# Placement of the high/low operand split of a batch's first tile in the attention phase (ScalarE and VectorE step order)

A Trainium2 kernel in raw Bass, reviewed for correctness before it was run.

## The reference

~~~python
import numpy as np
import jax
import jax.numpy as jnp
def _softmax(x, axis=-1):
    return jax.nn.softmax(x, axis=axis)
def _gelu(x):
    return jax.nn.gelu(x, approximate=True)
def _silu(x):
    return jax.nn.silu(x)
def _sigmoid(x):
    return jax.nn.sigmoid(x)
def _layernorm(x, axis=-1, eps=1e-05):
    m = jnp.mean(x, axis=axis, keepdims=True)
    v = jnp.var(x, axis=axis, keepdims=True)
    return (x - m) / jnp.sqrt(v + eps)
def _scatter_add(tgt, idx, src, axis=0):
    return tgt.at[idx].add(src)
def _segment_sum(src, seg, n):
    return jax.ops.segment_sum(src, seg, n)
kernel_name = 'mk_xattn_ffn_d1_seqx_r2_4ff449'
def setup_inputs(seed: int=0):
    np.random.seed(seed)
    _w = jnp.asarray
    def _rec_inputs():
        import jax
        import jax.numpy as jnp
        _rk = jax.random.key(seed)
        x = -7.109e-05 + 0.9999 * jax.random.normal(jax.random.fold_in(_rk, 1), (4, 1024, 1024), jnp.float32)
        _lenS = 1024 - jax.random.randint(jax.random.fold_in(_rk, 7), (4,), 0, max(1, 1024 // 4) + 1, jnp.int32)
        _lenS2 = 1024 - jax.random.randint(jax.random.fold_in(_rk, 8), (4,), 0, max(1, 1024 // 4) + 1, jnp.int32)
        _ctx_2048P = jax.random.normal(jax.random.fold_in(_rk, 11), (4, 16, 1024), jnp.float32)
        _ctx_2048c = jax.random.dirichlet(jax.random.fold_in(_rk, 511), 0.3 * jnp.ones((16,), jnp.float32), (4, 1024))
        _ctx_2048t = jnp.einsum('bsk,bkd->bsd', _ctx_2048c, _ctx_2048P)
        _ctx_2048t = _ctx_2048t * jax.lax.rsqrt(jnp.mean(jnp.square(_ctx_2048t)) + 1e-12) * 0.953939
        ctx_2048 = -3.05549e-07 + 0.0199987 * (_ctx_2048t + 0.3 * jax.random.normal(jax.random.fold_in(_rk, 611), (4, 1024, 1024), jnp.float32))
        return (x, ctx_2048)
    x, ctx_2048 = _rec_inputs()
    def _L0_xattn_setup():
        import jax, jax.numpy as jnp
        import numpy as np
        FP8_MAX = 448.0
        ACT_EPS = 0.0001
        W_EPS = 1e-06
        BLK = 128
        def quant_dequant_act_1x128(x):
            E, M, K = x.shape
            xb = x.reshape(E, M, K // BLK, BLK)
            amax = jnp.max(jnp.abs(xb), axis=-1, keepdims=True)
            safe = jnp.maximum(amax, ACT_EPS)
            q = (xb * (FP8_MAX / safe)).astype(jnp.float8_e4m3fn)
            return (q.astype(jnp.float32) * (safe / FP8_MAX)).reshape(E, M, K)
        def quant_dequant_weight_128x128(w):
            E, N, K = w.shape
            wb = w.reshape(E, N // BLK, BLK, K // BLK, BLK)
            amax = jnp.max(jnp.abs(wb), axis=(2, 4), keepdims=True)
            safe = jnp.maximum(amax, W_EPS)
            q = (wb * (FP8_MAX / safe)).astype(jnp.float8_e4m3fn)
            return (q.astype(jnp.float32) * (safe / FP8_MAX)).reshape(E, N, K)
        key = jax.random.key(seed)
        kx, kw = jax.random.split(key)
        E, M, K, N = (8, 2048, 1024, 1024)
        x = jax.random.normal(kx, (E, M, K), dtype=jnp.float32)
        weight = jax.random.normal(kw, (E, N, K), dtype=jnp.float32) * 0.02
        return {'x': x, 'weight': weight}
    _L0_xattn_all = _L0_xattn_setup()
    _L0_xattn_in = {k: v for k, v in _L0_xattn_all.items() if k in ()}
    del _L0_xattn_all
    def _L0_ffn_setup():
        import jax, jax.numpy as jnp
        import numpy as np
        B, S, H = (2, 1024, 1024)
        E, G, TKG, K = (32, 8, 4, 8)
        I, SI = (512, 1024)
        ROUTED_SCALE = 2.5
        def _moe_forward(hidden_states, router_w, router_bias, w_gate, w_up, w_down, sw_gate, sw_up, sw_down):
            x = hidden_states.reshape(-1, H)
            T = x.shape[0]
            logits = x.astype(jnp.float32) @ router_w.astype(jnp.float32)
            scores = jax.nn.sigmoid(logits)
            scores_grouped = (scores + router_bias).reshape(T, G, E // G)
            top2, _ = jax.lax.top_k(scores_grouped, 2)
            group_scores = top2.sum(-1)
            _, top_groups = jax.lax.top_k(group_scores, TKG)
            mask = jnp.ones((T, G), bool).at[jnp.arange(T)[:, None], top_groups].set(False)
            masked = jnp.where(mask[:, :, None], 0.0, scores_grouped).reshape(T, E)
            _, top_k_index = jax.lax.top_k(masked, K)
            tkw = jnp.take_along_axis(scores, top_k_index, axis=-1)
            tkw = tkw / tkw.sum(-1, keepdims=True)
            tkw = (tkw * ROUTED_SCALE).astype(hidden_states.dtype)
            flat_idx = top_k_index.reshape(-1)
            sort_idx = jnp.argsort(flat_idx)
            xs = jnp.repeat(x, K, axis=0)[sort_idx]
            group_sizes = jnp.bincount(flat_idx, length=E).astype(jnp.int32)
            gate = jax.lax.ragged_dot(xs, w_gate, group_sizes)
            up = jax.lax.ragged_dot(xs, w_up, group_sizes)
            down = jax.lax.ragged_dot(jax.nn.silu(gate) * up, w_down, group_sizes)
            unsort = jnp.argsort(sort_idx)
            routed = (down[unsort].reshape(T, K, H) * tkw[..., None]).sum(axis=1)
            shared = jax.nn.silu(x @ sw_gate) * (x @ sw_up) @ sw_down
            return (routed + shared).reshape(hidden_states.shape)
        key = jax.random.key(seed)
        ks = jax.random.split(key, 9)
        def w(k, shape, fan_in):
            return jax.random.normal(k, shape, jnp.float32) / np.float32(np.sqrt(fan_in))
        return dict(hidden_states=jax.random.normal(ks[0], (B, S, H), jnp.float32), router_w=w(ks[1], (H, E), H), router_bias=jnp.zeros((E,), jnp.float32), w_gate=w(ks[2], (E, H, I), H), w_up=w(ks[3], (E, H, I), H), w_down=w(ks[4], (E, I, H), I), sw_gate=w(ks[5], (H, SI), H), sw_up=w(ks[6], (H, SI), H), sw_down=w(ks[7], (SI, H), SI))
    _L0_ffn_all = _L0_ffn_setup()
    _L0_ffn_in = {k: v for k, v in _L0_ffn_all.items() if k in ('router_w', 'router_bias', 'w_gate', 'w_up', 'w_down', 'sw_gate', 'sw_up', 'sw_down')}
    del _L0_ffn_all
    return {'x': x, 'ctx_2048': ctx_2048, 'L0_ffn_router_w': _L0_ffn_in['router_w'], 'L0_ffn_router_bias': _L0_ffn_in['router_bias'], 'L0_ffn_w_gate': _L0_ffn_in['w_gate'], 'L0_ffn_w_up': _L0_ffn_in['w_up'], 'L0_ffn_w_down': _L0_ffn_in['w_down'], 'L0_ffn_sw_gate': _L0_ffn_in['sw_gate'], 'L0_ffn_sw_up': _L0_ffn_in['sw_up'], 'L0_ffn_sw_down': _L0_ffn_in['sw_down']}
def reference(x, ctx_2048, L0_ffn_router_w, L0_ffn_router_bias, L0_ffn_w_gate, L0_ffn_w_up, L0_ffn_w_down, L0_ffn_sw_gate, L0_ffn_sw_up, L0_ffn_sw_down):
    import jax
    import jax.numpy as jnp
    def _L0_xattn_ref(x, weight):
        import jax, jax.numpy as jnp
        import numpy as np
        FP8_MAX = 448.0
        ACT_EPS = 0.0001
        W_EPS = 1e-06
        BLK = 128
        def quant_dequant_act_1x128(x):
            E, M, K = x.shape
            xb = x.reshape(E, M, K // BLK, BLK)
            amax = jnp.max(jnp.abs(xb), axis=-1, keepdims=True)
            safe = jnp.maximum(amax, ACT_EPS)
            q = (xb * (FP8_MAX / safe)).astype(jnp.float8_e4m3fn)
            return (q.astype(jnp.float32) * (safe / FP8_MAX)).reshape(E, M, K)
        def quant_dequant_weight_128x128(w):
            E, N, K = w.shape
            wb = w.reshape(E, N // BLK, BLK, K // BLK, BLK)
            amax = jnp.max(jnp.abs(wb), axis=(2, 4), keepdims=True)
            safe = jnp.maximum(amax, W_EPS)
            q = (wb * (FP8_MAX / safe)).astype(jnp.float8_e4m3fn)
            return (q.astype(jnp.float32) * (safe / FP8_MAX)).reshape(E, N, K)
        xq = quant_dequant_act_1x128(x)
        wq = quant_dequant_weight_128x128(weight)
        return jnp.einsum('emk,enk->emn', xq, wq)
    def _L0_ffn_ref(hidden_states, router_w, router_bias, w_gate, w_up, w_down, sw_gate, sw_up, sw_down):
        import jax, jax.numpy as jnp
        import numpy as np
        B, S, H = (2, 1024, 1024)
        E, G, TKG, K = (32, 8, 4, 8)
        I, SI = (512, 1024)
        ROUTED_SCALE = 2.5
        def _moe_forward(hidden_states, router_w, router_bias, w_gate, w_up, w_down, sw_gate, sw_up, sw_down):
            x = hidden_states.reshape(-1, H)
            T = x.shape[0]
            logits = x.astype(jnp.float32) @ router_w.astype(jnp.float32)
            scores = jax.nn.sigmoid(logits)
            scores_grouped = (scores + router_bias).reshape(T, G, E // G)
            top2, _ = jax.lax.top_k(scores_grouped, 2)
            group_scores = top2.sum(-1)
            _, top_groups = jax.lax.top_k(group_scores, TKG)
            mask = jnp.ones((T, G), bool).at[jnp.arange(T)[:, None], top_groups].set(False)
            masked = jnp.where(mask[:, :, None], 0.0, scores_grouped).reshape(T, E)
            _, top_k_index = jax.lax.top_k(masked, K)
            tkw = jnp.take_along_axis(scores, top_k_index, axis=-1)
            tkw = tkw / tkw.sum(-1, keepdims=True)
            tkw = (tkw * ROUTED_SCALE).astype(hidden_states.dtype)
            flat_idx = top_k_index.reshape(-1)
            sort_idx = jnp.argsort(flat_idx)
            xs = jnp.repeat(x, K, axis=0)[sort_idx]
            group_sizes = jnp.bincount(flat_idx, length=E).astype(jnp.int32)
            gate = jax.lax.ragged_dot(xs, w_gate, group_sizes)
            up = jax.lax.ragged_dot(xs, w_up, group_sizes)
            down = jax.lax.ragged_dot(jax.nn.silu(gate) * up, w_down, group_sizes)
            unsort = jnp.argsort(sort_idx)
            routed = (down[unsort].reshape(T, K, H) * tkw[..., None]).sum(axis=1)
            shared = jax.nn.silu(x @ sw_gate) * (x @ sw_up) @ sw_down
            return (routed + shared).reshape(hidden_states.shape)
        return _moe_forward(hidden_states, router_w, router_bias, w_gate, w_up, w_down, sw_gate, sw_up, sw_down)
    x = x + _L0_xattn_ref(_layernorm(x, axis=-1), ctx_2048)
    x = x + _L0_ffn_ref(_layernorm(x, axis=-1), L0_ffn_router_w, L0_ffn_router_bias, L0_ffn_w_gate, L0_ffn_w_up, L0_ffn_w_down, L0_ffn_sw_gate, L0_ffn_sw_up, L0_ffn_sw_down)
    return x
_drawn_inputs = setup_inputs
def setup_inputs(seed=0):
    import zlib
    import numpy as np
    out = dict(_drawn_inputs(seed))
    spreads = {'L0_ffn_router_bias': (0.0, 0.1)}
    factors = {}
    for name, (base, spread) in spreads.items():
        noise = np.random.default_rng([zlib.crc32(name.encode()), seed]).standard_normal(out[name].shape)
        drawn = base * np.exp(spread * noise) if base else spread * noise
        out[name] = jnp.asarray(drawn.astype(out[name].dtype))
    for name, factor in factors.items():
        out[name] = (out[name] * factor).astype(out[name].dtype)
    return out
~~~

## The kernel before

This version passed the check below.

Parts that the change does not touch are left out, as marked.

~~~python
import concourse.bass as bass
from concourse import mybir
from contextlib import ExitStack
F32 = mybir.dt.float32
F32R = mybir.dt.float32r
BF16 = mybir.dt.bfloat16
I32 = mybir.dt.int32
U32 = mybir.dt.uint32
ALU = mybir.AluOpType
ACT = mybir.ActivationFunctionType
AX_X = mybir.AxisListType.X
RMAX = bass.bass_isa.ReduceOp.max
P = 128
B, S, H = 4, 1024, 1024
T = B * S
TT = T // P
BT = S // P
KB = H // P
E, G, TOPG, TOPK = 32, 8, 4, 8
EG = E // G
I = 512
IB = I // P
SH = 2
LN_EPS, ACT_EPS, W_EPS, FP8_MAX = 1e-5, 1e-4, 1e-6, 448.0
ROUTED_SCALE = 2.5
SHT = SH * TT
RT = (T * TOPK + (P - 1) * E) // P + 1
NT = SHT + RT
LT = NT + 3
NE = SH + E
CH = KB * I
PARTS = 4
CP = CH // PARTS
MT = 3 * P
MAGIC = 1.5 * 2.0 ** 23
LOG2E, LN2_HI, LN2_LO = 1.4426950408889634, 0.693145751953125, 1.42860677e-06
EXP_C = [1.0, 1 / 2, 1 / 6, 1 / 24, 1 / 120, 1 / 720, 1 / 5040]
TAKEN = -3.0e38
ROUTE_STEPS = 20
COUNT_TILE = 14
COUNT_PAIR = COUNT_TILE // 2
assert NT % 2 == 0 and NT <= MT - 1 and IB * H == CH
def xattn_moe_program(nc, x, ctx_in, router_w, router_b, w_gate, w_up, w_down, sw_gate, sw_up, sw_down, out):
    x_rows = x.rearrange("b s h -> (b s) h")
    ctx_rows = ctx_in.rearrange("b s h -> (b s) h")
    tokens = nc.dram_tensor("tokens", [T + P, H], F32, kind="Internal").ap()
    slots = nc.dram_tensor("slots", [P * LT, 2], I32, kind="Internal").ap()
    tile_sets = nc.dram_tensor("tile_sets", [2, MT], I32, kind="Internal").ap()
    with ExitStack() as stack:
        def sb(name, shape, dt=F32):
            return stack.enter_context(nc.sbuf_tensor(name, shape, dt))
        def sem(name):
            return stack.enter_context(nc.semaphore(name))
        w_hi = sb("w_hi", [P, 3, CH], F32R)
        w_lo = sb("w_lo", [P, 3, CH], F32R)
        w_raw = sb("w_raw", [P, 3, CH])
        xT_hi = sb("xT_hi", [P, KB, P], F32R)
        xT_lo = sb("xT_lo", [P, KB, P], F32R)
        hT_hi = sb("hT_hi", [P, IB, P], F32R)
        hT_lo = sb("hT_lo", [P, IB, P], F32R)
# ... lines 61 to 98 left out
        bank = [stack.enter_context(nc.psum_tensor(f"bank{n}", [P, 512], F32)) for n in range(8)]
# ... lines 100 to 120 left out
        s_back = sem("s_back")
        s_qT = sem("s_qT")
        s_qhi = sem("s_qhi")
        s_qlo = sem("s_qlo")
        s_prod = sem("s_prod")
        s_x1 = sem("s_x1")
        s_root = sem("s_root")
# ... lines 128 to 169 left out
        block = stack.enter_context(nc.Block())
        v3 = lambda ap, a, b: ap.rearrange("p (a b) -> p a b", a=a, b=b)
        ctxT_hi = w_hi.rearrange("p c n -> p (c n)")[:, CH:CH + KB * S].rearrange("p (k n) -> p k n", k=KB)
        ctxT_lo = w_lo.rearrange("p c n -> p (c n)")[:, CH:CH + KB * S].rearrange("p (k n) -> p k n", k=KB)
        wide = lambda n: scr[:, n, :]
        NP = TT * TOPK
# ... lines 176 to 187 left out
        def ring(buf, t):
            at = ((t.q * 2 + t.off % 4) % 4) * H
            return buf[:, bass.ds(at, H)]
        class At:
            def __init__(self, b, q, off):
                self.bv, self.bo = b
                self.q, self.off = q, off
                self.n = off % 2
            def lag(self, n):
                return At((self.bv, self.bo), self.q, self.off - n)
            def next_batch(self):
                return At((self.bv, self.bo + 1), self.q, self.off)
            def real(self):
                return not isinstance(self.bv, int) or 0 <= self.bo * BT + self.off < TT
            def count(self, per=1, more=0):
                return self.bv * (BT * per) + self.q * (2 * per) + ((self.bo * BT + self.off) * per + more)
            def half(self, per, more=0):
                return self.bv * (BT // 2 * per) + self.q * per + ((self.bo * (BT // 2) + self.off // 2) * per + more)
            def batch(self, per, more=0):
                return self.bv * per + ((self.bo + self.off // BT) * per + more)
            def within(self, per):
                return self.q * (2 * per) + (self.off % BT) * per
        def after(eng, s, n):
            if not isinstance(n, int) or n > 0:
                eng.wait_ge(s, n)
# ... lines 213 to 227 left out
        def _(sp):
            sp.dma_start(rw[:], router_w.rearrange("(k p) e -> p k e", p=P)).then_inc(s_rw, 16)
            sp.dma_start(bias[:], router_b.partition_broadcast(P)).then_inc(s_rw, 16)
            def loads(t):
                c = t.next_batch()
                if c.real():
                    after(sp, s_cround, c.count(1, -3))
                    sp.sem_inc(s_passed)
                    after(sp, s_cin[c.n], c.half(16))
                    sp.sem_inc(s_passed)
                    sp.dma_start(ring(cin, c), ctx_rows[bass.ds(c.count(P), P), :]).then_inc(s_cin[c.n], 16)
                if t.real():
                    after(sp, s_x1, t.count(1, -3))
                    sp.sem_inc(s_passed)
                    after(sp, s_xin[t.n], t.half(16))
                    sp.sem_inc(s_passed)
                    sp.dma_start(ring(xin, t), x_rows[bass.ds(t.count(P), P), :]).then_inc(s_xin[t.n], 16)
# ... lines 245 to 247 left out
            for s in range(SH):
                for c, src in enumerate((sw_gate, sw_up, sw_down)):
                    if s == 0:
                        sp.wait_ge(*((s_cround, TT), (s_x1, TT), (s_qT, 2 * TT))[c])
                    else:
                        sp.wait_ge(s_wlo, PARTS * (3 * (s - 1) + c + 1))
# ... lines 254 to 263 left out
        def _(pool):
# ... lines 265 to 292 left out
            def pool_step(t):
                c = t.next_batch()
                if c.real():
                    pool.wait_ge(s_amax, c.count(1, 1))
                    after(pool, s_cinv, c.count(1, -1))
                    pool.sem_inc(s_passed)
                    pool.partition_all_reduce(amax_all[c.n][:], amax_c[:], P, RMAX).then_inc(s_amax_all, 1)
                c = c.lag(1)
                if c.real():
                    row = ring(cin, c)
# ... lines 303 to 305 left out
                    pool.wait_ge(s_csum, c.count(1, 1))
                    after(pool, s_cT, c.count(1))
                    pool.sem_inc(s_passed)
                    pool.tensor_tensor(cq[:], row, cstep, ALU.subtract).then_inc(s_cround, 1)
                z = t.lag(3)
                if z.real():
                    pool.wait_ge(s_norm, z.count(1, 1))
                    pool.sem_inc(s_passed)
                    pool.dma_start(tokens[bass.ds(z.count(P), P), :], wide(1)).then_inc(s_norm_st, 16)
                if t.real():
                    pool.wait_ge(s_scaled, t.count(1, 1))
                    pool.tensor_tensor(quot[t.n], quot[t.n], step, ALU.add).then_inc(s_zq, 1)
                    pool.wait_ge(s_zq, t.count(1, 1))
                    pool.tensor_tensor(quot[t.n], quot[t.n], step, ALU.subtract).then_inc(s_round, 1)
                z = t.lag(2)
                if z.real():
                    pool.wait_ge(s_x1, z.count(1, 1))
# ... lines 323 to 358 left out
            pool.wait_ge(s_norm_st, 16 * TT)
            for n in range(2):
                pool.wait_ge(s_idx_g[n], 16)
                gather(n)
            pool.wait_ge(s_gath[0], 16)
            load_idx(idx_g[0], 2, s_idx_g[0])
            first = ROUTE_STEPS // 2 + 1
            with pool.Fori(0, first) as it:
                for n in range(2):
                    tile_step(it, n)
            pool.wait_ge(s_sets, 1)
            for d in range(2):
                with nc.allow_non_contiguous_dma(reason="three values per partition"):
                    pool.dma_start(tile_sets[d:d + 1, :].rearrange("a (c p) -> p (a c)", p=P), set_i[:, d, :]).then_inc(s_meta_st, 16)
            pool.wait_ge(s_meta_st, 32)
            pool.dma_start(tile_row[:, :, SHT:MT], tile_sets[:, SHT:MT].rearrange("(o d) m -> o d m", o=1)).then_inc(s_meta, 16)
            pool.wait_ge(s_slots, 1)
            with pool.Fori(0, TT // 2) as i:
                for h in range(2):
                    after(pool, s_slot_st, i * (32 * TOPK) + h * (16 * TOPK))
                    pool.tensor_copy(stage_rows[:], slot_rows[:, bass.ds(i * (2 * TOPK) + h * TOPK, TOPK)]).then_inc(s_stage, 1)
                    pool.tensor_copy(stage_picks[:], picks.rearrange("p n two -> p (n two)")[:, bass.ds(i * (4 * TOPK) + h * (2 * TOPK), 2 * TOPK)]).then_inc(s_stage, 1)
                    pool.wait_ge(s_stage, i * 4 + (2 * h + 2))
                    pool.sem_inc(s_passed)
                    for k in range(TOPK):
                        pool.indirect_dma_start(out=slots[:, :], out_offset=bass.IndirectOffsetOnAxis(ap=stage_rows[:, k:k + 1].bitcast(U32), axis=0),
                                                in_=stage_picks[:, 2 * k:2 * k + 2], in_offset=None).then_inc(s_slot_st, 16)
                    tile_step(i + first, h)
            with pool.Fori(first + TT // 2, SHT // 2 - 2) as it:
                for n in range(2):
                    tile_step(it, n)
            pool.wait_ge(s_slot_st, 16 * TOPK * TT)
            pairs = pool.value_load(pairs_i[0:1, 0:1], min_val=SHT // 2 + 1, max_val=NT // 2)
            with pool.Fori(SHT // 2 - 2, NT // 2) as it:
                with pool.If(it < pairs):
                    for n in range(2):
                        tile_step(it, n)
            for s, more in ((s_add[0], 0), (s_add[1], 0), (s_idx_g[0], 32), (s_idx_g[1], 16), (s_idx_s[0], 16), (s_idx_s[1], 16), (s_gath[0], 16), (s_gath[1], 16)):
                pool.wait_ge(s, pairs * 16 + more)
                pool.sem_inc(s_passed)
        @block.scalar
        def _(act):
            def root(k, t):
                act.wait_ge(s_var[k], t.count(1, 1))
                act.activation(sd[k][:], sm[k][:, 0:1], ACT.Sqrt).then_inc(s_sqrt[k], 1)
            def context_hi(t, h):
                after(act, s_prod, t.batch(2 * BT, h - 1))
                after(act, s_cqT, t.batch(BT, BT // 2 * (h + 1)))
                for k in range(KB):
                    for i in range(4 * h, 4 * h + 4):
                        ins = act.activation(ctxT_hi[:, k, i * P:(i + 1) * P], qT[:, (i * KB + k) * P:(i * KB + k + 1) * P],
                                             ACT.Copy, scale=cscale[:, i * KB + k:i * KB + k + 1])
                    ins.then_inc(s_chi, 1)
            def context_quotient(c):
                if c.real():
                    act.wait_ge(s_cinv, c.count(1, 1))
                    for k in range(KB):
                        part = ring(cin, c)[:, k * P:(k + 1) * P]
                        ins = act.activation(part, part, ACT.Copy, scale=cinv[:, 1, k:k + 1])
                    ins.then_inc(s_cquot, 1)
            def act_step(t):
                c = t.next_batch()
                if t.real():
                    root(0, t)
                z = t.lag(3)
                if z.real():
                    act.wait_ge(s_root, z.count(1, 1))
                    after(act, s_norm_st, z.count(16))
                    after(act, s_nT, z.count(2))
                    act.activation(wide(1), row_out_t[z.n], ACT.Identity, bias=sm[1][:, 5:6], scale=sm[1][:, 4:5]).then_inc(s_norm, 1)
                if c.off != 0:
                    context_quotient(c)
                z = t.lag(1)
                if z.real():
                    after(act, s_prod, z.count(2))
                    for h in range(2):
                        act.wait_ge(s_qT, z.count(2, h + 1))
                        act.activation(xT_hi[:, 4 * h:4 * h + 4, :], v3(bank[h][:], 4, P), ACT.Copy).then_inc(s_qhi, 1)
                z = t.lag(4)
                if z.real():
                    act.wait_ge(s_logit, z.count(1, 1))
                    act.activation(wide(0)[:, bass.ds(z.count(E), E)], bank[4][:, 0:E], ACT.Copy).then_inc(s_logit_s, 1)
                z = t.lag(3)
                if z.real():
                    after(act, s_logit, z.count(1))
                    for h in range(2):
                        act.wait_ge(s_nT, z.count(2, h + 1))
                        act.activation(wide(2)[:, h * 512:(h + 1) * 512], bank[2 + h][:], ACT.Copy).then_inc(s_nTs, 1)
                z = c.lag(2)
                if z.real():
                    act.wait_ge(s_cT, z.count(1, 1))
                    after(act, s_clo, z.batch(2 * KB))
                    act.activation(qT[:, bass.ds(z.within(H), H)], bank[5][:].bitcast(BF16), ACT.Copy).then_inc(s_cqT, 1)
                if t.real() and t.off == 1:
                    context_hi(t, 1)
                z = t.lag(2)
                if z.real():
                    root(1, z)
                if t.real():
                    act.wait_ge(s_round, t.count(1, 1))
                    for k in range(KB):
                        ins = act.activation(quot[t.n][:, k * P:(k + 1) * P], quot[t.n][:, k * P:(k + 1) * P], ACT.Copy, scale=qscale[t.n][:, 2, k:k + 1])
                    ins.then_inc(s_back, 1)
                if t.real() and t.off == 0:
                    context_hi(t, 0)
                if c.off == 0:
                    context_quotient(c)
            phase_a(act, act_step)
            def split_hi(c, loaded):
                act.wait_ge(s_raw[c], loaded)
                for s in range(PARTS):
                    part = slice(s * CP, (s + 1) * CP)
                    act.activation(w_hi[:, c, part], w_raw[:, c, part], ACT.Copy).then_inc(s_whi, 1)
            def gathered_hi(k):
                for c in range(2):
                    act.wait_ge(s_xT, k * 2 + (c + 1))
                    act.activation(xT_hi[:, 4 * c:4 * c + 4, :], v3(bank[c][:], 4, P), ACT.Copy).then_inc(s_xhi, 1)
            split_hi(0, 16)
            act.wait_ge(s_prod, 2 * TT)
            for c in (1, 2):
                split_hi(c, 16)
            gathered_hi(0)
            def tile(it, n):
                t = it * 2 + n
                last = act.value_load(tile_row[0:1, 1, bass.ds(t, 1)], min_val=0, max_val=1)
                set_no = act.value_load(tile_row[0:1, 0, bass.ds(t, 1)], min_val=0, max_val=NE - 1)
                act.wait_ge(s_gate, t + 1)
                act.wait_ge(s_h, t * 2)
                act.activation(silu[:], bank[2][:], ACT.Silu).then_inc(s_silu, 1)
                with act.If(last > 0):
                    split_hi(0, set_no * 16 + 32)
                for u in range(2):
                    act.wait_ge(s_hT, t * 2 + (u + 1))
                    act.activation(hT_hi[:, 2 * u:2 * u + 2, :], v3(bank[5][:, 0:256], 2, P), ACT.Copy).then_inc(s_hhi, 1)
                act.wait_ge(s_up, t * 2 + 2)
                gathered_hi(t + 1)
                with act.If(last > 0):
                    split_hi(1, set_no * 16 + 32)
                    act.wait_ge(s_down, t * 2 + 2)
                    split_hi(2, set_no * 16 + 32)
                for c in range(2):
                    act.wait_ge(s_down, t * 2 + (c + 1))
                    if c == 0:
                        act.wait_ge(s_idx_s[n], it * 16 + 16)
                        if n == 0:
                            act.wait_ge(s_add[0], it * 16)
                        else:
                            act.wait_ge(s_add[1], it * 16)
                    act.activation(row_out_t[n][:, c * 512:(c + 1) * 512], bank[6 + c][:], ACT.Copy,
                                   scale=idx_s[n][:, 1:2].bitcast(F32)).then_inc(s_y, 1)
            with act.Fori(0, SHT // 2) as it:
                for n in range(2):
                    tile(it, n)
            act.wait_ge(s_meta, 16)
            pairs = act.value_load(pairs_i[0:1, 0:1], min_val=SHT // 2 + 1, max_val=NT // 2)
            with act.Fori(SHT // 2, NT // 2) as it:
                with act.If(it < pairs):
                    for n in range(2):
                        tile(it, n)
        @block.vector
        def _(v):
            chain = [None, 0, 0]
            def start(s, before):
                chain[:] = [s, before, 0]
            def link(ins):
                chain[2] += 1
                ins.then_inc(chain[0], 1)
                v.wait_ge(chain[0], chain[1] + chain[2])
            def moments(src, k):
                v.bn_stats(stats[k][:, 0, :], src[:, 0:512])
                link(v.bn_stats(stats[k][:, 1, :], src[:, 512:1024]))
                v.sem_inc(s_passed)
                link(v.bn_aggr(mv[k][:], stats[k].rearrange("p a b -> p (a b)")))
                v.tensor_scalar(sm[k][:, 0:1], mv[k][:, 1:2], LN_EPS, None, ALU.add).then_inc(s_var[k], 1)
            def inverse_root(k):
                m = sm[k]
                link(v.reciprocal(m[:, 1:2], sd[k][:]))
                link(v.scalar_tensor_tensor(m[:, 2:3], m[:, 1:2], m[:, 0:1], m[:, 1:2], ALU.mult, ALU.mult))
                link(v.tensor_scalar(m[:, 3:4], m[:, 2:3], -0.5, 1.5, ALU.mult, ALU.add))
                link(v.tensor_tensor(m[:, 4:5], m[:, 3:4], m[:, 1:2], ALU.mult))
            def rounding_step(dst, src):
                link(v.tensor_scalar(dst.bitcast(U32), src.bitcast(U32), 0x7F800000, None, ALU.bitwise_and))
                return v.tensor_scalar(dst, dst, 2.0 ** -6, 1.5 * 2.0 ** 20, ALU.max, ALU.mult)
            K_CS, K_C, K_Q, K_P, K_R = 1, 2, 13, 2, 4
            def context_lo(t, h):
                for k in range(KB):
                    v.wait_ge(s_chi, t.batch(2 * KB, KB * h + k + 1))
                    for i in range(4 * h, 4 * h + 4):
                        ins = v.scalar_tensor_tensor(ctxT_lo[:, k, i * P:(i + 1) * P], qT[:, (i * KB + k) * P:(i * KB + k + 1) * P],
                                                     cscale[:, i * KB + k:i * KB + k + 1], ctxT_hi[:, k, i * P:(i + 1) * P].bitcast(F32),
                                                     ALU.mult, ALU.subtract)
                    ins.then_inc(s_clo, 1)
            def context_scales(c):
                if c.real():
                    start(s_dve_ctx, c.count(K_C))
                    v.wait_ge(s_amax_all, c.count(1, 1))
                    link(v.tensor_scalar(cinv[:, 0, :], amax_all[c.n][:], W_EPS, None, ALU.max))
                    link(v.reciprocal(cinv[:, 1, :], cinv[:, 0, :]))
                    v.tensor_scalar(cscale[:, bass.ds(c.within(KB), KB)], cinv[:, 0, :], 1.0 / FP8_MAX, None, ALU.mult)
                    v.tensor_scalar(cinv[:, 1, :], cinv[:, 1, :], FP8_MAX, None, ALU.mult).then_inc(s_cinv, 1)
                    assert chain[2] == K_C, chain
            def dve_step(t):
                c = t.next_batch()
                if c.real():
                    v.wait_ge(s_cin[c.n], c.half(16, 16))
                    after(v, s_amax_all, c.count(1))
                    v.tensor_reduce(amax_c[:], v3(ring(cin, c), KB, P), AX_X, ALU.max, apply_absolute_value=True).then_inc(s_amax, 1)
                z = c.lag(1)
                if z.real():
                    start(s_dve_cs, z.count(K_CS))
                    v.wait_ge(s_cquot, z.count(1, 1))
                    after(v, s_cround, z.count(1))
                    rounding_step(cstep, ring(cin, z)).then_inc(s_cstep, 1)
                    assert chain[2] == K_CS, chain
                if t.real():
                    start(s_dve_q, t.count(K_Q))
                    v.wait_ge(s_xin[t.n], t.half(16, 16))
                    moments(ring(xin, t), 0)
                    mine = list(chain)
                if c.off != 0:
                    context_scales(c)
                z = t.lag(3)
                if z.real():
                    start(s_dve_r, z.count(K_R))
                    v.wait_ge(s_sqrt[1], z.count(1, 1))
                    after(v, s_norm, z.count(1))
                    inverse_root(1)
                    v.scalar_tensor_tensor(sm[1][:, 5:6], mv[1][:, 0:1], -1.0, sm[1][:, 4:5], ALU.mult, ALU.mult).then_inc(s_root, 1)
                    assert chain[2] == K_R, chain
                if t.real():
                    chain[:] = mine
                    q, qs = quot[t.n], qscale[t.n]
                    v.wait_ge(s_sqrt[0], t.count(1, 1))
                    inverse_root(0)
                    after(v, s_qT, t.count(2, -2))
                    link(v.tensor_scalar(q, ring(xin, t), mv[0][:, 0:1], sm[0][:, 4:5], ALU.subtract, ALU.mult))
                    link(v.tensor_reduce(amax[:], v3(q, KB, P), AX_X, ALU.max, apply_absolute_value=True))
                    link(v.tensor_scalar(qs[:, 0, :], amax[:], ACT_EPS, None, ALU.max))
                    link(v.reciprocal(qs[:, 1, :], qs[:, 0, :]))
                    v.tensor_scalar(qs[:, 1, :], qs[:, 1, :], FP8_MAX, None, ALU.mult)
                    link(v.tensor_scalar(qs[:, 2, :], qs[:, 0, :], 1.0 / FP8_MAX, None, ALU.mult))
                    link(v.tensor_tensor(v3(q, KB, P), v3(q, KB, P), qs[:, 1, :].unsqueeze(2).to_broadcast([P, KB, P]), ALU.mult))
                    after(v, s_round, t.count(1))
                    rounding_step(step, q).then_inc(s_scaled, 1)
                    assert chain[2] == K_Q, chain
                z = t.lag(2)
                if z.real():
                    after(v, s_x1_st[z.n], z.half(16))
                    after(v, s_norm, z.count(1, -1))
                    for h in range(2):
                        cols = slice(h * 512, (h + 1) * 512)
                        v.wait_ge(s_prod, z.count(2, h + 1))
                        ins = v.tensor_tensor(row_out_t[z.n][:, cols], bank[6 + h][:], ring(xin, z)[:, cols], ALU.add)
                    ins.then_inc(s_x1, 1)
                y = t.lag(1)
                if y.real():
                    for h in range(2):
                        v.wait_ge(s_qhi, y.count(2, h + 1))
                        v.tensor_tensor(xT_lo[:, 4 * h:4 * h + 4, :], v3(bank[h][:], 4, P),
                                        xT_hi[:, 4 * h:4 * h + 4, :].bitcast(F32), ALU.subtract).then_inc(s_qlo, 1)
                if t.real() and t.off == 1:
                    context_lo(t, 1)
                if z.real():
                    start(s_dve_p, z.count(K_P))
                    v.wait_ge(s_x1, z.count(1, 1))
                    after(v, s_root, z.count(1))
                    moments(row_out_t[z.n], 1)
                    assert chain[2] == K_P, chain
                if t.real() and t.off == 0:
                    context_lo(t, 0)
                if c.off == 0:
                    context_scales(c)
            v.wait_ge(s_const, 18)
            phase_a(v, dve_step)
            def split_lo(c, parts, before):
                for s in parts:
                    part = slice(s * CP, (s + 1) * CP)
                    v.wait_ge(s_whi, before + (c * PARTS + s + 1))
                    v.tensor_tensor(w_lo[:, c, part], w_raw[:, c, part], w_hi[:, c, part].bitcast(F32), ALU.subtract).then_inc(s_wlo, 1)
            def gathered_lo(k):
                for c in range(2):
                    v.wait_ge(s_xhi, k * 2 + (c + 1))
                    v.tensor_tensor(xT_lo[:, 4 * c:4 * c + 4, :], v3(bank[c][:], 4, P),
                                    xT_hi[:, 4 * c:4 * c + 4, :].bitcast(F32), ALU.subtract).then_inc(s_xlo, 1)
            def tile(it, n):
                t = it * 2 + n
                early = isinstance(t, int)
                if not early:
                    last = v.value_load(tile_row[0:1, 1, bass.ds(t, 1)], min_val=0, max_val=1)
                    set_no = v.value_load(tile_row[0:1, 0, bass.ds(t, 1)], min_val=0, max_val=NE - 1)
                    with v.If(last > 0):
                        split_lo(0, range(0, PARTS // 2), set_no * (3 * PARTS) + 3 * PARTS)
                v.wait_ge(s_silu, t + 1)
                for u in range(2):
                    cols = slice(256 * u, 256 * u + 256)
                    v.wait_ge(s_up, t * 2 + (u + 1))
                    v.tensor_tensor(hid[:, cols], bank[3 + u][:, 0:256], silu[:, cols], ALU.mult).then_inc(s_h, 1)
                    v.wait_ge(s_hhi, t * 2 + (u + 1))
                    v.tensor_tensor(hT_lo[:, 2 * u:2 * u + 2, :], v3(bank[5][:, 0:256], 2, P),
                                    hT_hi[:, 2 * u:2 * u + 2, :].bitcast(F32), ALU.subtract).then_inc(s_hlo, 1)
                gathered_lo(t + 1)
                if not early:
                    with v.If(last > 0):
                        split_lo(0, range(PARTS // 2, PARTS), set_no * (3 * PARTS) + 3 * PARTS)
                        for c in (1, 2):
                            split_lo(c, range(PARTS), set_no * (3 * PARTS) + 3 * PARTS)
                    v.sem_inc(s_passed)
            tte = lambda n: wide(n).rearrange("p (i e) -> p i e", e=E)
            eti = lambda n: wide(n).rearrange("p (e i) -> p e i", i=TT)
            four = wide(1).rearrange("p (q m) -> p q m", m=EG)
            q4 = lambda n, m: wide(n)[:, 256 * m:256 * m + 256]
            def scores_1():
                start(s_dve, 0)
                v.wait_ge(s_logit_s, TT)
                v.wait_ge(s_rw, 32)
                v.wait_ge(s_norm_st, 16 * TT)
                link(v.tensor_scalar(wide(0), wide(0), -80.0, 80.0, ALU.max, ALU.min))
                link(v.tensor_scalar(wide(1), wide(0), -LOG2E, MAGIC, ALU.mult, ALU.add))
                link(v.tensor_scalar(wide(1), wide(1), MAGIC, None, ALU.subtract))
                link(v.scalar_tensor_tensor(wide(2), wide(1), -LN2_HI, wide(0), ALU.mult, ALU.subtract))
                link(v.scalar_tensor_tensor(wide(2), wide(1), -LN2_LO, wide(2), ALU.mult, ALU.add))
                link(v.tensor_scalar(wide(3), wide(2), EXP_C[-1], None, ALU.mult))
# ... lines 681 to 737 left out
            def counts():
                v.wait_ge(s_count, 4)
                for c in range(2):
                    last = v.tensor_copy(wide(2)[:, 512 * c:512 * c + 512], bank[4 + c][:])
                link(last)
                for c in range(2):
                    last = v.tensor_tensor(wide(0)[:, 512 * c:512 * c + 512], bank[2 + c][:], wide(2)[:, 512 * c:512 * c + 512], ALU.subtract)
                last.then_inc(s_counted, 1)
                v.wait_ge(s_counted, 1)
            def places_1():
# ... lines 748 to 752 left out
                link(v.tensor_tensor_scan(ef[:, 4, :], ef[:, 3, :], ef[:, 2, :], 0.0, ALU.mult, ALU.add))
                link(v.tensor_tensor(ef[:, 5, :], ef[:, 4, :], ef[:, 2, :], ALU.subtract))
                link(v.tensor_scalar(ef[:, 6, :], ef[:, 5, :], float(SHT), float(P), ALU.add, ALU.mult))
                link(v.tensor_scalar(ef[:, 7, :], ef[:, 4, :], float(SHT), None, ALU.add))
# ... lines 757 to 771 left out
            def tables():
# ... lines 773 to 788 left out
                v.tensor_copy(set_i[:, 0, :], tile_c[:, 0, :])
                v.tensor_tensor(set_i[:, 1, :], tile_c[:, 1, :], tile_c[:, 0, :], ALU.subtract).then_inc(s_sets, 1)
            split_lo(0, range(PARTS), 0)
            gathered_lo(0)
# ... lines 793 to 832 left out
        def _(pe):
# ... lines 834 to 843 left out
            def pe_step(t):
                z = t.lag(1)
                if z.real():
                    pe.wait_ge(s_back, z.count(1, 1))
                    after(pe, s_qlo, z.count(2))
                    for c in range(2):
                        transposes(bank[c], quot[z.n], c, s_qT)
                y = t.lag(3)
                if y.real():
                    pe.wait_ge(s_norm, y.count(1, 1))
                    after(pe, s_nTs, y.count(2))
                    for c in range(2):
                        transposes(bank[2 + c], wide(1), c, s_nT)
                y = t.lag(4)
                if y.real():
                    pe.wait_ge(s_nTs, y.count(2, 2))
                    after(pe, s_logit_s, y.count(1))
                    for k in range(KB):
                        last = pe.matmul(bank[4][:, 0:E], wide(2)[:, k * P:(k + 1) * P], rw[:, k, :], start=k == 0, stop=k == KB - 1)
                    last.then_inc(s_logit, 1)
                if z.real():
                    pe.wait_ge(s_qlo, z.count(2, 2))
                    after(pe, s_x1, z.count(1))
                for h in range(2):
                    if z.real():
                        cols = slice(512 * h, 512 * h + 512)
                        for k in range(KB):
                            pe.wait_ge(s_clo, z.batch(2 * KB, KB * h + k + 1))
                            last = products(bank[6 + h][:], (xT_hi[:, k, :], xT_lo[:, k, :]),
                                            (ctxT_hi[:, k, cols], ctxT_lo[:, k, cols]), k == 0, k == KB - 1)
                        last.then_inc(s_prod, 1)
                    c = t.next_batch().lag(1)
                    if h == 0 and c.real():
                        pe.wait_ge(s_cround, c.count(1, 1))
                        after(pe, s_cqT, c.count(1))
                        for k in range(KB):
                            last = pe.transpose(bank[5][:].bitcast(BF16)[:, k * P:(k + 1) * P], cq[:, k * P:(k + 1) * P], ident_b[:])
                        last.then_inc(s_cT, 1)
            phase_a(pe, pe_step)
            def count_picks():
                pe.wait_ge(s_sel, 1)
                pe.wait_ge(s_hlo, 2 * COUNT_TILE + 2)
                for n, m in ((2, tri), (4, ones)):
                    for c in range(2):
                        pe.matmul(bank[n + c][:], m[:], sel_e[:, 512 * c:512 * c + 512], start=True, stop=True).then_inc(s_count, 1)
                pe.wait_ge(s_counted, 1)
            def gathered(n, k, rows):
                pe.wait_ge(s_gath[n], rows)
                for c in range(2):
                    transposes(bank[c], row_in_t[n], c, s_xT)
            w_of = lambda c, n: tuple(w[:, c, :].rearrange("p (k n) -> p k n", n=n) for w in (w_hi, w_lo))
            pe.wait_ge(s_qlo, 2 * TT)
            gathered(0, 0, 16)
            def tile(it, n):
# ... lines 898 to 902 left out
                for k in range(KB):
                    last = products(bank[2][:], (xT_hi[:, k, :], xT_lo[:, k, :]), (hi[:, k, :], lo[:, k, :]), k == 0, k == KB - 1)
                last.then_inc(s_gate, 1)
                pe.wait_ge(s_wlo, set_no * (3 * PARTS) + 2 * PARTS)
                hi, lo = w_of(1, I)
                def hidden(u):
                    pe.wait_ge(s_h, t * 2 + (u + 1))
                    pe.wait_ge(s_hlo, t * 2 + u)
                    for m in range(2):
                        last = pe.transpose(bank[5][:, m * P:(m + 1) * P], hid[:, (2 * u + m) * P:(2 * u + m + 1) * P], ident[:])
                    last.then_inc(s_hT, 1)
                for u in range(2):
                    cols = slice(256 * u, 256 * u + 256)
                    for k in range(KB):
                        if u == 1 and k == KB - 2:
                            hidden(0)
                        last = products(bank[3 + u][:, 0:256], (xT_hi[:, k, :], xT_lo[:, k, :]),
                                        (hi[:, k, cols], lo[:, k, cols]), k == 0, k == KB - 1)
                    last.then_inc(s_up, 1)
# ... lines 922 to 926 left out
                for u in range(2):
                    pe.wait_ge(s_hlo, t * 2 + (u + 1))
                    for h in range(2):
                        cols = slice(512 * h, 512 * h + 512)
                        for m in (2 * u, 2 * u + 1):
                            last = products(bank[6 + h][:], (hT_hi[:, m, :], hT_lo[:, m, :]),
                                            (hi[:, m, cols], lo[:, m, cols]), m == 0, m == IB - 1)
                        if u == 1:
# ... lines 935 to 950 left out
_INS = ['x', 'ctx_2048', 'L0_ffn_router_w', 'L0_ffn_router_bias', 'L0_ffn_w_gate', 'L0_ffn_w_up', 'L0_ffn_w_down',
        'L0_ffn_sw_gate', 'L0_ffn_sw_up', 'L0_ffn_sw_down']
def kernel(**inputs):
# ... lines 954 to 959 left out
    for name in _INS:
        a = _np.ascontiguousarray(inputs[name])
        arrays[f"in_{name}_dram"] = a
        args.append(nc.dram_tensor(f"in_{name}_dram", a.shape, _mybir.dt.from_np(a.dtype), kind="ExternalInput").ap())
    args.append(nc.dram_tensor("out_0_dram", (T + P, H), F32, kind="ExternalOutput").ap())
# ... lines 965 to 968 left out
~~~

## The change

In the attention phase each step splits the previous tile's transposed activations into `xT_hi` on ScalarE and `xT_lo` on VectorE before the products run. The change puts the two halves of that split into helpers, `operand_hi` and `operand_lo`. On the second step of every batch (`t.off == 1`) both helpers run at the head of the step, ahead of the layer-norm and context work. The first tile of a batch then reaches TensorE sooner, while every other step keeps the old order.

~~~diff
--- before.py
+++ after.py
@@ -415,10 +415,18 @@
                     for k in range(KB):
                         part = ring(cin, c)[:, k * P:(k + 1) * P]
                         ins = act.activation(part, part, ACT.Copy, scale=cinv[:, 1, k:k + 1])
                     ins.then_inc(s_cquot, 1)
+            def operand_hi(z):
+                if z.real():
+                    after(act, s_prod, z.count(2))
+                    for h in range(2):
+                        act.wait_ge(s_qT, z.count(2, h + 1))
+                        act.activation(xT_hi[:, 4 * h:4 * h + 4, :], v3(bank[h][:], 4, P), ACT.Copy).then_inc(s_qhi, 1)
             def act_step(t):
                 c = t.next_batch()
+                if t.off == 1:
+                    operand_hi(t.lag(1))
                 if t.real():
                     root(0, t)
                 z = t.lag(3)
                 if z.real():
@@ -427,14 +435,10 @@
                     after(act, s_nT, z.count(2))
                     act.activation(wide(1), row_out_t[z.n], ACT.Identity, bias=sm[1][:, 5:6], scale=sm[1][:, 4:5]).then_inc(s_norm, 1)
                 if c.off != 0:
                     context_quotient(c)
-                z = t.lag(1)
-                if z.real():
-                    after(act, s_prod, z.count(2))
-                    for h in range(2):
-                        act.wait_ge(s_qT, z.count(2, h + 1))
-                        act.activation(xT_hi[:, 4 * h:4 * h + 4, :], v3(bank[h][:], 4, P), ACT.Copy).then_inc(s_qhi, 1)
+                if t.off != 1:
+                    operand_hi(t.lag(1))
                 z = t.lag(4)
                 if z.real():
                     act.wait_ge(s_logit, z.count(1, 1))
                     act.activation(wide(0)[:, bass.ds(z.count(E), E)], bank[4][:, 0:E], ACT.Copy).then_inc(s_logit_s, 1)
@@ -556,10 +560,18 @@
                     link(v.reciprocal(cinv[:, 1, :], cinv[:, 0, :]))
                     v.tensor_scalar(cscale[:, bass.ds(c.within(KB), KB)], cinv[:, 0, :], 1.0 / FP8_MAX, None, ALU.mult)
                     v.tensor_scalar(cinv[:, 1, :], cinv[:, 1, :], FP8_MAX, None, ALU.mult).then_inc(s_cinv, 1)
                     assert chain[2] == K_C, chain
+            def operand_lo(z):
+                if z.real():
+                    for h in range(2):
+                        v.wait_ge(s_qhi, z.count(2, h + 1))
+                        v.tensor_tensor(xT_lo[:, 4 * h:4 * h + 4, :], v3(bank[h][:], 4, P),
+                                        xT_hi[:, 4 * h:4 * h + 4, :].bitcast(F32), ALU.subtract).then_inc(s_qlo, 1)
             def dve_step(t):
                 c = t.next_batch()
+                if t.off == 1:
+                    operand_lo(t.lag(1))
                 if c.real():
                     v.wait_ge(s_cin[c.n], c.half(16, 16))
                     after(v, s_amax_all, c.count(1))
                     v.tensor_reduce(amax_c[:], v3(ring(cin, c), KB, P), AX_X, ALU.max, apply_absolute_value=True).then_inc(s_amax, 1)
@@ -609,14 +621,10 @@
                         cols = slice(h * 512, (h + 1) * 512)
                         v.wait_ge(s_prod, z.count(2, h + 1))
                         ins = v.tensor_tensor(row_out_t[z.n][:, cols], bank[6 + h][:], ring(xin, z)[:, cols], ALU.add)
                     ins.then_inc(s_x1, 1)
-                y = t.lag(1)
-                if y.real():
-                    for h in range(2):
-                        v.wait_ge(s_qhi, y.count(2, h + 1))
-                        v.tensor_tensor(xT_lo[:, 4 * h:4 * h + 4, :], v3(bank[h][:], 4, P),
-                                        xT_hi[:, 4 * h:4 * h + 4, :].bitcast(F32), ALU.subtract).then_inc(s_qlo, 1)
+                if t.off != 1:
+                    operand_lo(t.lag(1))
                 if t.real() and t.off == 1:
                     context_lo(t, 1)
                 if z.real():
                     start(s_dve_p, z.count(K_P))
~~~

## The check

The check is the build for the chip, then a run in the instruction-level simulator with its race detector on. The run must end, and the outputs must be finite and agree with the reference within bounds. The ways it can end:

A. it passes
B. a data race: two accesses to the same memory (SBUF, PSUM or DRAM) that nothing orders, a PSUM bank conflict among them
C. a semaphore race: a wait that different increments can meet, or an increment or clear that is not ordered with a wait and can change what the wait sees
D. deadlock or hang: instructions wait on each other for ever, whether the build finds the cycle, the simulator stops, or the run times out
E. NaN or inf turns up in an output or on the way
F. wrong values: finite, but they differ from the reference by more than the check allows
G. a read of memory that was never written or still holds another tile's data, or an access out of bounds
H. the build refuses the kernel: no space, an operand or instruction that the hardware rules do not allow, or a check of the builder such as low-precision accumulation
I. the chip stops the program with an error

## The review, before the run

Let n be the step with `t.off == 1`, so the moved work is tile n-1, the first tile of its batch. `phase_a` is not shown. The existing `t.off == 0/1` tests on `context_hi` and `context_lo` already require each of those offsets to occur once per batch.

**Every tile split once.** The two guards `t.off == 1` and `t.off != 1` are complementary, so each step calls each helper once. In the drain, off 0 gives tile 31 through the old place, and off 1 gives index 32, which `real()` rejects. `s_qhi` and `s_qlo` still rise by 2 per tile in tile order.

**Deadlock, the main risk.** VectorE now stops at the head of step n for `s_qhi` = 2(n-1)+1 and +2. ScalarE's head of step n needs two things:
- `s_prod` >= 2(n-1), which is products(n-2) in PE step n-1.
- `s_qT` for n-1, the first work of PE step n.

Neither may depend on ScalarE or VectorE work of step n.
- The transposes of n-1 need `s_back` = n, which is ScalarE step n-1. They also need `s_qlo` >= 2(n-1), which is VectorE step n-1 at the old place.
- Products(n-2) need x1(n-3), done in VectorE step n-1, and `s_clo` of the previous batch, because off -1 floors to batch -1.
- Between the halves PE step n-1 transposes context n+6. That needs Pool's cround(n+6) of step n-1, VectorE's cstep of step n-1 and `s_cquot` from ScalarE step n-2. `s_cqT` >= n+6 comes from ScalarE step n-1.
- ScalarE step n-1 ends with `context_hi(t, 0)`, which needs `s_prod` 16b-1, the first half of products(n-2). Then `context_quotient` needs `s_cinv`, set by VectorE at the end of step n-1 after `context_lo(t, 0)`.

Every edge lands in step n-1 or earlier, so there is no cycle. For n = 1, tile 0's transposes themselves wait only for `s_back` of step 0.

**`xT_lo` overwrite, the place that deserves the least trust.** VectorE used to pass `v.wait_ge(s_prod, z.count(2, h + 1))` for tile n-2 before writing `xT_lo`. It no longer does so in this step. The order now runs through ScalarE: `after(act, s_prod, z.count(2))` precedes both `s_qhi` increments that VectorE waits for. The value 2(n-1) is the second half of products(n-2). The Trainium skill's TensorE page says matmuls finish in program order, so all reads of the old operand are done.

**`xT_hi`.** The helper carries its own `s_prod` wait, so the overwrite stays guarded.

**Banks 0 and 1.** PE writes, then `s_qT`, ScalarE reads, `s_qhi`, VectorE reads, `s_qlo`, and the next transposes wait `after(pe, s_qlo, z.count(2))`. No two engines share a bank unordered.

**Banks 6 and 7.** `s_qlo` of n-1 no longer implies that x1(n-2) has drained them. PE still waits `after(pe, s_x1, z.count(1))` = n-1, which is exactly that drain.

**Order VectorE no longer learns from `s_qhi`.** It no longer implies ScalarE's root, norm and context quotient of step n.
- `sm[1]` columns 4 and 5 are guarded by `after(v, s_norm, z.count(1))`.
- `row_out_t` is guarded by `after(v, s_norm, z.count(1, -1))` and `s_x1_st`.
- `cinv` is guarded by the `s_cquot` wait of the same step.
- `quot` and `qscale` are guarded by `after(v, s_qT, t.count(2, -2))`.
- `context_lo(t, 1)` waits `s_chi`, which follows those ScalarE operations.

**Same-engine chains.** `operand_lo` uses neither `link` nor `start`, so `chain`, `mine` and the K asserts are undisturbed.

**Names.** `z` inside the helpers is local. `dve_step` still holds `t.lag(2)` when it reaches `s_dve_p`, and `act_step` rebinds `z` to `t.lag(4)`.

**Numerics, shapes and space.** The instructions, operands and dtypes are the same, with no new tile or semaphore. Results should be bit-identical. Every read follows the same producer wait, so no unwritten byte is read.

Chances: A 93%, B 3%, C 1%, D 2%, E 0%, F 0.5%, G 0%, H 0.5%, I 0%.
Forecast: A.

## The result

The version passed the check.

## Which parts matter

Each of these was run through the same check:

- the change without its part at lines 431 to 436 (from `z = t.lag(1)`) of the kernel before: failed with a data race ("RaceCondition: Single-core race (core 0) / WRITE(xT_hi) without proper synchronization with prior op READ(xT_hi) which is PE instruction #74, but this WRITE is only synchronized with PE instructions through #72. / Prior Instruction I-7796 :  PE Matmult out=[dt.float32@bank6_set:[[512, 128], [1, 512]]] in=[dt.float32r@w_lo_set+4096:[[12288, 128], [1, 512]], dt.float32r@xT_hi_set:[[1024, 128], [1, 128]]] start_tensor_calc=False stop_tensor_calc=False tile_size=(128, 128) tile_position=(0, 0) ")

## Why

**Each tile is split exactly once.** The call at the head runs under `if t.off == 1:`, and the old place now runs under `if t.off != 1:`, on ScalarE and on VectorE. So `s_qhi` and `s_qlo` still rise by 2 per tile, in tile order.

The run with a part left out shows what this pairing carries. With the ScalarE hunk at lines 431 to 436 left out, the old unconditional block stays beside the new head call. In a step with off 1, ScalarE then splits the same tile twice.

The second split waits for the same values, `after(act, s_prod, z.count(2))` and `act.wait_ge(s_qT, z.count(2, h + 1))`. Both were already met at the head. By then the first split has let VectorE raise `s_qlo`, so TensorE may be reading `xT_hi` for that tile's products, and nothing holds the second write back.

The reported race fits. It is a write of `xT_hi` against a matmul into `bank6` that reads `w_lo_set+4096`, which is `ctxT_lo` at k = 0, columns 0 to 511.

The numbers also fit step 1, if only transposes and matmuls are counted, from one. Eight contexts at `KB` = 8 transposes each make 64. Tile 0 adds four transposes per bank over two banks, giving 72. The products of tile 0 follow, and #74 is the second of them. The helper `products` is in lines left out, so this is a match and not a proof. `s_qhi` would also run 2 ahead after each such step; the run stopped at the race first.

**`xT_hi` in the full change.** For tile n-1 in step n, `after(act, s_prod, z.count(2))` waits for 2(n-1), the last half of the products of tile n-2. The wait moved with the write. It is the wait that names those reads. The `s_qT` waits for tile n-1 cover them too, because its transposes follow those products in TensorE's program order, so leaving `s_prod` out need not race (not run).

**`xT_lo`.** At the old place VectorE had itself passed `v.wait_ge(s_prod, z.count(2, h + 1))` for tile n-2. At the head it has not. The order now goes PE to ScalarE by `s_prod` (and by `s_qT`, raised later in PE's program order), then ScalarE to VectorE by `s_qhi`. The race detector accepted this.

**Banks 6 and 7.** `s_qlo` no longer implies that VectorE has drained tile n-2. PE still waits `after(pe, s_x1, z.count(1))`, which is n-1 and covers that drain.

**Deadlock.** In code order, VectorE stops first in step n at `v.wait_ge(s_qhi, ...)`. ScalarE's head there needs `s_qT` of tile n-1 and `s_prod` at 2(n-1).
- The transposes open PE step n and need `s_back` of tile n-1, from step n-1 of ScalarE.
- The products of tile n-2 sit in PE step n-1 and need context lows of the previous batch.

Neither needs VectorE or ScalarE work of step n. If the head call were used at a place where the products it waits for still needed a later `context_lo` of the same VectorE step, it would close a cycle (not run).

**Not settled.** No run leaves out the VectorE hunk or any single wait, so which of those is needed rests on reading. `phase_a` is left out above. Whether the change saves time is not shown.

## On a chip

The ordering rests on semaphores raised by the last matmul of a half, and the Trainium skill's TensorE page says that matmuls start and complete in program order, which supports it on silicon. The banks are handed over by semaphores in the code, so no collision is expected. Nothing shown is a chip run or a timing.

## The review in hindsight

The forecast was right. Two steps decided it. The first was "The two guards `t.off == 1` and `t.off != 1` are complementary, so each step calls each helper once". The run without the ScalarE hunk confirms that this matters: there the split happens twice in such a step and a race on `xT_hi` follows.

The second was finding that VectorE had lost its own `s_prod` wait ahead of the `xT_lo` write, and replacing it by the path through ScalarE's `after(act, s_prod, z.count(2))`. The deadlock trace placed every needed event in step n-1 or earlier, or at the start of PE step n, which the pass bears out.

The review drew only a count from the complementary guards. A repeated split would also rewrite an operand in use, since its waits are already met. That leaves the verdict untouched.

## What to carry to other kernels

When a piece of work is moved for some loop steps only, check that the old and new places exclude each other exactly. A repeat need not be harmless: where its waits are absolute counts that the first pass already met, it can overwrite an operand that another engine is reading, as the run with one hunk left out shows. Move the guarding wait together with the write, and for every wait the engine no longer passes before that write, name the path that still gives the order.
